# A change to a kernel

A Trainium2 kernel in raw Bass. Each change is traced through the code before it is run; then its result is given, and at the end why.

## The inputs

From the reference program:

~~~python
kernel_name = 'mk_adaln_d2_jaxref_r8_3477c4'
~~~

The reference program's inputs, by name, type and shape:

~~~text
L0_attn_x: float32 [8, 512, 128]
L0_attn_Wq: float32 [128, 128]
L0_attn_bq: float32 [128]
L0_attn_Wk: float32 [128, 128]
L0_attn_bk: float32 [128]
L0_attn_Wv: float32 [128, 128]
L0_attn_bv: float32 [128]
L0_attn_Wo: float32 [128, 128]
L0_attn_bo: float32 [128]
L0_attn_conv_w: float32 [8, 1, 3]
L0_attn_conv_b: float32 [8]
L0_ffn_g1: float32 [128]
L0_ffn_be1: float32 [128]
L0_ffn_mix_w: float32 [128, 128]
L0_ffn_mix_b: float32 [128]
L0_ffn_g2: float32 [128]
L0_ffn_be2: float32 [128]
L0_ffn_router_w: float32 [128, 8]
L0_ffn_w1: float32 [8, 128, 512]
L0_ffn_b1: float32 [8, 512]
L0_ffn_w2: float32 [8, 512, 128]
L0_ffn_b2: float32 [8, 128]
L0_c: float32 [8, 128]
L0_wmod: float32 [128, 768]
L1_attn_in_proj_w: float32 [512, 128]
L1_attn_conv_w: float32 [256, 1, 4]
L1_attn_conv_b: float32 [256]
L1_attn_x_proj_w: float32 [288, 256]
L1_attn_dt_proj_w: float32 [256, 256]
L1_attn_dt_proj_b: float32 [256]
L1_attn_A_log: float32 [256, 16]
L1_attn_D: float32 [256]
L1_attn_out_proj_w: float32 [128, 256]
L1_ffn_router_w: float32 [128, 8]
L1_ffn_router_b: float32 [8]
L1_ffn_w_c_fc: float32 [8, 128, 512]
L1_ffn_b_c_fc: float32 [8, 1, 512]
L1_ffn_w_gate: float32 [8, 128, 512]
L1_ffn_b_gate: float32 [8, 1, 512]
L1_ffn_w_c_proj: float32 [8, 512, 128]
L1_ffn_b_c_proj: float32 [8, 1, 128]
L1_c: float32 [8, 128]
L1_wmod: float32 [128, 768]
~~~

## The kernel

This version passes the check below. Parts that the changes do not touch are left out, as marked.

~~~python
from contextlib import ExitStack
import numpy as np
import concourse.bass as bass
from concourse import mybir
from concourse.alu_op_type import AluOpType as ALU
F32, BF16, F16, I32, U32 = mybir.dt.float32, mybir.dt.bfloat16, mybir.dt.float16, mybir.dt.int32, mybir.dt.uint32
ACT = mybir.ActivationFunctionType
AX = mybir.AxisListType
B, S, D = 8, 512, 128
P = 128
NT = S // P
HEADS, HD = 8, 16
TOPK = int(S * 0.2)
SCALE = 0.25 * 1.25
W_LO, W_HI = 25.0, 31.0
E, F = 8, 512
FC = F // P
DI, NS = 256, 16
DC = DI // P
CAP = int(1.2 * 2 * S // E)
SLOTS = E * CAP
CHUNKS = (SLOTS + P - 1) // P
PICKS = 2 * NT
LN_EPS = 1e-5
BIG = 1e30
Q_PART = (0, 0, 0, 1, 1, 1, 2, 2)
K_PART = (0, 1, 2, 0, 1, 2, 0, 1)
TILES = NT * HEADS
GROUPS = 4
GT = TILES // GROUPS
ZT = TILES // 2
GUESS = 0.8725
SIGNS = (8, 14, 14, 0)
SLOPE = 1.0 / 140.0
ROUNDS = len(SIGNS)
WIN_LO, WIN_HI = TOPK - 8, TOPK - 1
MIDDLE = (WIN_LO + WIN_HI) / 2.0
FAR = 30.0
STEEP = 125.0
FULL = (TOPK + 7) // 8
PERIOD = 309.9
TIMETABLE = {
# ... lines 43 to 73 left out
    def __init__(self, sem, per, unit, lag, fresh):
        self.sem, self.per, self.unit, self.lags = sem, per, unit, lag if isinstance(lag, tuple) else (lag,)
        self.when, self.fresh = [], fresh
    def up(self, ins):
        ins.then_inc(self.sem, self.unit)
        self.fresh.append(self)
        return ins
    def reached(self, end):
        self.when.append(end + self.lags[len(self.when) % len(self.lags)])
    def at(self, b, i=0):
        assert b * self.per + i >= 0
        return self.sem, (b * self.per + i + 1) * self.unit
    def known(self, value):
        n = value // self.unit
        return self.when[n - 1] if n <= len(self.when) else None
    def all(self, b):
        return self.at(b, self.per - 1)
class Own:
    def __init__(self, eng, sem):
        self.eng, self.sem, self.n = eng, sem, 0
    def up(self, ins):
        ins.then_inc(self.sem, 1)
        self.n += 1
        return self.n
    def settle(self):
        self.eng.wait_ge(self.sem, self.n)
def build_program(nc, A, out):
    with ExitStack() as ctx:
        emit(nc, ctx, A, out)
def emit(nc, ctx, A, out):
    sb = lambda name, shape, dt=F32: ctx.enter_context(nc.sbuf_tensor(name, shape, dt))
    ps = lambda name, shape, dt=F32: ctx.enter_context(nc.psum_tensor(name, shape, dt))
    pe, act, dve, pool, sp = nc.tensor, nc.scalar, nc.vector, nc.gpsimd, nc.sync
    sem = lambda name: ctx.enter_context(nc.semaphore("s_" + name))
    fresh, signals = [], {}
    def sig(name, per=1, unit=1, lag=None):
        one = Signal(sem(name), per, unit, lag or (0.1 if unit == 1 else 2.8), fresh)
        signals[one.sem.name] = one
        return one
    od, oa = Own(dve, sem("dve")), Own(act, sem("act"))
# ... lines 114 to 125 left out
    slots = nc.dram_tensor("slots", (SLOTS + PICKS * P, D), F32, kind="Internal").ap()
    results = nc.dram_tensor("results", (CHUNKS * P, D), F32, kind="Internal").ap()
    places = sb("places", [P, 8 * FULL])
    EARLY = (("Wq", [P, P]), ("Wk", [P, P]), ("Wv", [P, P]), ("WoA", [P, P]), ("WoB", [P, P]), ("Wo", [P, P]),
             ("bq", [P, 1]), ("bk", [P, 1]), ("bv", [P, 1]), ("bo", [P, 1]), ("attn_cb", [P, 1]), ("attn_cw", [P, 3]),
             ("cT", [P, 2, B]), ("A_log", [P, DC, NS]))
    LATER = (("mix_w", [P, P]), ("g1", [P, 1]), ("be1", [P, 1]), ("g2", [P, 1]), ("be2", [P, 1]), ("mix_b", [P, 1]),
# ... lines 133 to 146 left out
    WF = [sb(f"WF_{s}", [P, F]) for s in range(2)]; WG = [sb(f"WG_{s}", [P, F]) for s in range(2)]
    WP = [sb(f"WP_{s}", [P, FC, D]) for s in range(2)]
# ... lines 149 to 151 left out
    def up_at(b, layer, e):
        return upw[e % 2].at(b, (e // 2, 4 + 2 * (e // 2) + 1)[layer])
    def down_at(b, layer, e):
        return downw[e % 2].at(b, 4 * layer + e // 2)
    def sp_up_weights(m):
        layer, e = m // E % 2, m % E
        if m >= 2 * E * B:
            return
        for t, name in (((W1, "w1"),), ((WF, "wfc"), (WG, "wgate")))[layer]:
            upw[e % 2].up(sp.dma_start(t[e % 2][:], A[name][e]))
    def sp_down_weights(m):
        layer, e = m // E % 2, m % E
        if m >= 2 * E * B:
            return
        downw[e % 2].up(sp.dma_start(WP[e % 2][:], A[("w2", "wproj")[layer]][e]))
    class Space:
        def __init__(self, name, norms):
            self.nrm = sb(name + "_nrm", [P, NT, D])
            self.stats = sb(name + "_stats", [P, NT, 6]); self.mv = sb(name + "_mv", [P, NT, 2])
            self.rstd = sb(name + "_rstd", [P, NT]); self.vpe = sb(name + "_vpe", [P, NT])
            self.hT = sb(name + "_hT", [P, S])
            self.c = [sb(f"{name}_c{i}", [P, S]) for i in range(3)]
            self.bank = [ps(f"ps_{name}{i}", [P, S]) for i in range(4)]
            self.norms = norms
            self.var, self.rooted = sig(name + "_var", norms), sig(name + "_rooted", norms)
            self.normal, self.turned = sig(name + "_normal", norms * NT), sig(name + "_turned", norms)
            self.normed = sig(name + "_normed", norms)
    att, rest = Space("att", 1), Space("rest", 5)
    in_tiles = lambda t: t[:].rearrange("p (a b) -> p a b", b=P)
    xr = [sb(f"xr{i}", [P, NT, D]) for i in range(3)]
    xin, sent = [sig(f"xin{i}", 1, 16) for i in range(3)], sig("sent", 1, 16)
    z16 = sb("z16", [P, ZT, S], F16)
    wmod = z16[:].rearrange("p i t -> p (i t)").bitcast(F32)[:, 0:12 * P].rearrange("p (l n) -> p l n", l=2)
    QT = sb("QT", [P, S]); KT = sb("KT", [P, S])
    both_parts = sb("both_parts", [P, 2, 3, S], BF16)
    parts, parts2 = both_parts[:, 0], both_parts[:, 1]
    qk = sb("qk", [P, 2, HEADS, S], BF16)
    qs, ks = qk[:, 0], qk[:, 1]
    Vp = sb("Vp", [P, NT, HEADS, 32])
    Qpad = sb("Qpad", [P, NT, HEADS, 4, HD], BF16)
    gsum = sb("gsum", [P, S])
    wmask = sb("wmask", [P, TILES, S], BF16)
    zs = [z16[:].rearrange("p i t -> p (i t)").bitcast(F32)[:, n * S:(n + 1) * S] for n in range(6)]
    prob, tsc, pT = zs[0:2], zs[2:4], [t.rearrange("p (a b) -> p a b", b=P) for t in zs[4:6]]
    CTX = 12
    ctx_ = z16[:, CTX:].rearrange("p i t -> p (i t)").bitcast(F32).rearrange("p (a t) -> p a t", a=2)
    best = [sb(f"best{u}", [P, 8 * FULL]) for u in range(2)]; pick = sb("pick", [P, 8 * FULL])
    general = att.c[0]
    lent = [both_parts[:].rearrange("p a b t -> p (a b t)"), att.nrm[:].rearrange("p j d -> p (j d)"), att.hT[:], gsum[:],
            att.c[1][:], att.c[0][:]]
    z_at = [z16[:, i, :] for i in range(ZT)]
    for t in lent:
        t = t.bitcast(F16)
        z_at += [t[:, n:n + S] for n in range(0, t.shape[1], S)]
    assert len(z_at) == TILES
    tc, lo_tc, hi_tc, d_tc = (sb(n, [P, 2, TILES]) for n in ("tc", "lo_tc", "hi_tc", "d_tc"))
    g_ = {n: sb("g_" + n, [P, TILES]) for n in ("tn", "r", "rank", "v", "bad")}
    gi = {n: sb("gi_" + n, [P, 1, TILES], I32) for n in ("over", "under")}
    flagf = sb("flagf", [1, TILES + 1]); flag = sb("flag", [1, TILES + 1], I32)
    row_ms, row_scale = sb("row_ms", [P, TILES]), sb("row_scale", [P, TILES])
    km = sb("km", [P, 1]); gram = sb("gram", [P, P])
    pool_pad = sb("pool_pad", [P, S + 2])
    mx, nmx, rsum, rrec = (sb(n, [P, NT, HEADS]) for n in ("mx", "nmx", "rsum", "rrec"))
    rexp = sb("rexp", [P, HEADS, 32]); och = sb("och", [P, 2, P])
    k_ps, q_ps, v_ps, kt, qt = sig("k_ps"), sig("q_ps"), sig("v_ps"), sig("kt"), sig("qt")
    centred, kturned, krows, gram_ps, gramd = sig("centred"), sig("kturned"), sig("krows"), sig("gram_ps"), sig("gramd")
    qturned, gq_ps, qgq, len_ps, lens, roots = sig("qturned"), sig("gq_ps"), sig("qgq"), sig("len_ps"), sig("lens"), sig("roots")
    splitted, bounced, stacked = sig("splitted", 3), sig("bounced", 9, 16, 3.5), sig("stacked", 14, 16, (4.2, 5.2, 6.2, 6.7, 7.2, 7.7, 8.3, 8.7, 9.2, 9.6, 9.8, 4.2, 5.2, 5.9))
    qread, qcut, vkept = sig("qread", NT), sig("qcut", NT), sig("vkept", NT)
    raw, zed = sig("raw", TILES), sig("zed", TILES)
    aim, signed, counted = sig("aim", ROUNDS), sig("signed", sum(SIGNS)), sig("counted")
    tallied, ranked = sig("tallied"), sig("ranked")
    below, masked, weighed, gathered = sig("below", TILES), sig("masked", TILES), sig("weighed", TILES), sig("gathered", TILES)
    summed, folded, keyed = sig("summed", GROUPS), sig("folded", GROUPS), sig("keyed", GROUPS)
    pooled, pool_ps, padded = sig("pooled"), sig("pool_ps"), sig("padded")
    scored, emph, expd = sig("scored", TILES), sig("emph", TILES), sig("expd", TILES)
    pturned, carried, mixed = sig("pturned", TILES), sig("carried", TILES), sig("mixed", TILES)
    shared, shareT, chosen, divided = sig("shared", NT), sig("shareT", NT), sig("chosen", NT), sig("divided", NT)
    proj_ps, projected, outT, attended = sig("proj_ps"), sig("projected"), sig("outT"), sig("attended")
    sil2, gat2, hfc2, hg2 = (sb(n, [P, 2, S]) for n in ("sil", "gat", "hfc", "hg"))
    sil, gat, hfc, hg = ([t[:, u] for u in range(2)] for t in (sil2, gat2, hfc2, hg2))
    cbs = [sb(f"cbs{i}", [P, S]) for i in range(4)]
    sm = {n: sb("sm_" + n, [P, NT, E]) for n in ("lg", "p", "t", "oh1", "oh2", "c")}
    sv = {n: sb("sv_" + n, [P, NT]) for n in ("m", "s", "r", "v1", "v2", "p1", "p2")}
    CT = rest.c[0][0:E]
    cols = sb("cols", [P, 4, DC, S])
    cpart = sb("cpart", [3 * 32, S], BF16); cmid = sb("cmid", [3 * 32, S], BF16)
    cres = sb("cres", [3 * 32, S])
    oh12 = sb("oh12", [P, PICKS, E], BF16)
    at_f = sb("at_f", [P, PICKS, E]); beyond = sb("beyond", [P, PICKS], I32)
    slot, goes = sb("slot", [P, PICKS], U32), sb("goes", [P, PICKS], U32)
    flat = lambda t: t[:].rearrange("p u t -> p (u t)")
    room = cols[:].rearrange("p n c t -> p (n c t)")
    tokT, resT = room[:, 0:CHUNKS * P], room[:, 2 * CHUNKS * P:3 * CHUNKS * P]
    rowsS = room[:, CHUNKS * P:2 * CHUNKS * P].rearrange("p (c d) -> p c d", d=D)
    back = room[:, 0:PICKS * P].rearrange("p (m d) -> p m d", d=D)
    wide = FC * CAP
    prods = [flat(hg2)[:, 0:wide], flat(gat2)[:, 0:wide]]
# ... lines 250 to 256 left out
    spreadsBC = nc.dram_tensor("spreads", (2 * NS, S), F32, kind="Internal").ap()
# ... lines 258 to 290 left out
        built.up(pool.affine_select(out=ident[:], in_=ident[:], compare_op=ALU.not_equal, fill=1.0, base=0,
                                    pattern=[[-1, P]], channel_multiplier=1))
# ... lines 293 to 295 left out
        built.up(pool.affine_select(out=ob, in_=ob, compare_op=ALU.is_ge, fill=0.0, base=0,
                                    pattern=[[-HD, HEADS], [0, HD]], channel_multiplier=1)); pool.wait_ge(*built.at(0, 4))
        built.up(pool.affine_select(out=ob, in_=ob, compare_op=ALU.is_ge, fill=0.0, base=HD - 1,
                                    pattern=[[HD, HEADS], [0, HD]], channel_multiplier=-1))
# ... lines 300 to 302 left out
        built.up(pool.affine_select(out=minus_big[:], in_=minus_big[:], compare_op=ALU.not_equal, fill=-BIG, base=0,
                                    pattern=[[-1, P]], channel_multiplier=1))
# ... lines 305 to 313 left out
        built.up(pool.affine_select(out=upto[:], in_=upto[:], compare_op=ALU.is_ge, fill=0.0, base=0,
                                    pattern=[[1, P]], channel_multiplier=-1))
        built.up(pool.iota(spare[:], pattern=[[P, PICKS]], base=SLOTS, channel_multiplier=1))
    def pool_one_hots():
        hot.up(pool.memset(onehot[:], 0.0)); pool.wait_ge(*hot.at(0, 0))
        hot.up(pool.memset(stacker[:], 0.0)); pool.wait_ge(*hot.at(0, 1))
        for a in range(3):
            hot.up(pool.affine_select(out=onehot[:], in_=onehot[:], compare_op=ALU.not_equal, fill=1.0, base=-32 * a,
                                      pattern=[[-1, E], [0, P]], channel_multiplier=1)); pool.wait_ge(*hot.at(0, 2 + 2 * a))
            hot.up(pool.affine_select(out=stacker[:], in_=stacker[:], compare_op=ALU.not_equal, fill=1.0, base=32 * a,
                                      pattern=[[-1, 96]], channel_multiplier=1)); pool.wait_ge(*hot.at(0, 3 + 2 * a))
    def act_setup():
        act.wait_ge(*loaded.all(0))
        siluc.up(act.activation(wts["cT"][:], wts["cT"][:], ACT.Silu))
        siluc.up(act.activation(Aneg[:], wts["A_log"][:], ACT.Exp))
    def pe_setup():
        pe.wait_ge(*loaded.all(0))
        pe.wait_ge(*siluc.at(0, 0))
        for l in range(2):
            for j in range(6):
                mm = pe.matmul(att.bank[l][:, j * B:(j + 1) * B], wmod[:, l, j * P:(j + 1) * P], wts["cT"][:, l, :], start=True, stop=True)
            modp.up(mm)
        bop.up(pe.matmul(att.bank[3][:, 0:1], wts["Wo"][:], wts["bv"][:], start=True, stop=True))
    def dve_setup():
# ... lines 338 to 347 left out
        for l in range(2):
# ... lines 349 to 353 left out
            od.up(dve.tensor_scalar(sgn[:], modT[l][:], 0.0, 2.0, ALU.is_ge, ALU.mult)); od.settle()
            od.up(dve.tensor_scalar(sgn[:], sgn[:], 1.0, None, ALU.subtract)); od.settle()
            od.up(dve.tensor_tensor(stA[:], modT[l][:], sgn[:], ALU.mult)); od.settle()
            od.up(dve.tensor_scalar(stA[:], stA[:], 0.25, None, ALU.max)); od.settle()
            od.up(dve.tensor_tensor(modT[l][:, :, 2:3], stA[:, :, 2:3], sgn[:, :, 2:3], ALU.mult))
            ready.up(dve.tensor_tensor(modT[l][:, :, 5:6], stA[:, :, 5:6], sgn[:, :, 5:6], ALU.mult))
# ... lines 360 to 378 left out
    def dve_late():
        gbs.up(dve.tensor_scalar(gbh[:], modT[1][:, :, 5], 0.5, None, ALU.mult))
        dve.wait_ge(*turnedP.at(0))
        gbs.up(dve.tensor_tensor(gbb[:], modT[1][:, :, 5:6].broadcast_to([P, B, E]),
                                 rest.bank[0][:, 0:E].rearrange("p (a e) -> p a e", a=1).broadcast_to([P, B, E]), ALU.mult))
        yield 0.4
        yield turnedP.at(0, 1)
# ... lines 386 to 392 left out
    def started(eng):
        eng.wait_ge(*built.all(0))
        eng.wait_ge(*cleared.all(0))
        eng.wait_ge(*ready.all(0))
        eng.wait_ge(*loaded.all(0))
    def pe_norm(w, b, k, bank, whole=False):
        for j in range(NT):
            n = k * NT + (NT - 1 if whole else j)
            yield w.normal.at(b, n)
            pe.wait_ge(*w.normal.at(b, n))
            mm = pe.transpose(in_tiles(bank)[:, j, :], w.nrm[:, j, :], ident[:])
        w.turned.up(mm)
        yield 1.32
    def act_norm(w, b, k, bank, scale, shift, dst):
        yield w.turned.at(b, k)
        act.wait_ge(*w.turned.at(b, k))
        w.normed.up(act.activation(dst[:], bank[:], ACT.Identity, bias=shift, scale=scale))
        yield 0.81
    def dve_norm(w, b, k, src):
# ... lines 412 to 423 left out
        for j in range(NT):
            w.normal.up(dve.tensor_scalar(w.nrm[:, j, :], src[:, j, :], w.mv[:, j, 0:1], w.rstd[:, j:j + 1],
                                          ALU.subtract, ALU.mult))
            yield 0.36
    def pool_norm(w, b, k):
        yield w.var.at(b, k)
        pool.wait_ge(*w.var.at(b, k))
        w.rooted.up(pool.tensor_tensor(w.rstd[:], w.vpe[:], halfs[:, 0:NT], ALU.pow))
        yield 1.06
    def dve_split(src, dst, res, last):
        od.up(dve.tensor_copy(dst[:, 0, :], src)); od.settle()
        od.up(dve.tensor_tensor(res, src, dst[:, 0, :], ALU.subtract)); od.settle()
        od.up(dve.tensor_copy(dst[:, 1, :], res)); od.settle()
        last.up(dve.tensor_tensor(dst[:, 2, :], res, dst[:, 1, :], ALU.subtract))
    def sp_bounce(b, n, src, k):
        yield splitted.at(b, k)
        sp.wait_ge(*splitted.at(b, k))
        for a in range(3):
            bounced.up(sp.dma_start(A["bounce"][n, a].rearrange("d (h t) -> h d t", h=HEADS), src[:, a, :]))
            yield 0.45
    def sp_stack_k():
        for c in range(0, 8, 3):
            here = K_PART[c:c + 3]
            stacked.up(sp.dma_start(ks[c * HD:(c + len(here)) * HD].rearrange("p h t -> p (h t)"),
                                    A["bounce"][0, 0:len(here)].rearrange("a d x -> (a d) x")))
            yield 0.45
# ... lines 450 to 472 left out
    def prepare_banks(b):
        return att.bank if b == 0 else 4 * (att.bank[1],)
# ... lines 475 to 528 left out
    def pe_values(b):
        bank = prepare_banks(b)[2]
        for j in range(NT):
            mm = pe.matmul(bank[:, j * P:(j + 1) * P], att.hT[:, j * P:(j + 1) * P], wts["Wv"][:], start=True, stop=True)
        v_ps.up(mm)
        yield 0.55
    def pe_turn_q(b):
        bank = prepare_banks(b)[0]
        for j in range(NT):
            mm = pe.transpose(in_tiles(bank)[:, j, :], QT[:, j * P:(j + 1) * P], ident[:])
        qturned.up(mm)
        yield 0.70
# ... lines 541 to 558 left out
    def pool_prepare(b):
        yield from pool_norm(att, b, 0)
        yield lens.at(b)
        pool.wait_ge(*lens.at(b))
        roots.up(pool.tensor_tensor(row_scale[:], row_ms[:], halfs[:], ALU.pow))
        yield 1.20
    def dve_rows(b):
        yield xin[b % 3].at(b // 3)
        dve.wait_ge(*xin[b % 3].at(b // 3))
        if b:
            yield counted.at(b - 1)
            dve.wait_ge(*counted.at(b - 1))
        yield from dve_norm(att, b, 0, xr[b % 3])
    def dve_values(b):
        bank = prepare_banks(b)[2]
        yield v_ps.at(b)
        dve.wait_ge(*v_ps.at(b))
        for j in range(NT):
            vkept.up(dve.tensor_copy(Vp[:, j, :, 0:HD], bank[:, j * P:(j + 1) * P].rearrange("p (h d) -> p h d", d=HD)))
            yield 0.26
    def dve_prepare(b):
# ... lines 580 to 611 left out
        dve.wait_ge(*len_ps.at(b))
        lens.up(dve.tensor_scalar(row_ms[:], bk[3][:, 0:TILES], (S * W_LO) ** 2 / S, 2.0 ** -40, ALU.mult, ALU.max))
        yield 0.25
        yield qturned.at(b)
# ... lines 616 to 622 left out
        for j in range(NT):
            qread.up(dve.tensor_tensor(qres[:, j], qrow[:, j], Qpad[:, j, :, 0], ALU.subtract))
            yield 0.26
        yield qread.all(b)
# ... lines 627 to 632 left out
        for j in range(NT):
            qcut.up(dve.tensor_tensor(Qpad[:, j, :, 2], qres[:, j], Qpad[:, j, :, 1], ALU.subtract))
            yield 0.27
        yield from dve_guess(b)
        if b:
            yield from dve_values(b)
    def pe_raw(i, bank, stop):
        j, h = i % NT, i // NT
        return pe.matmul(bank[:], qs[:, h, j * P:(j + 1) * P], ks[:, h, :], start=True, stop=stop)
    def pe_refill(b):
        for i in range(TILES):
            if i >= 3:
                yield zed.at(b, i - 3)
                pe.wait_ge(*zed.at(b, i - 3))
            elif b:
                free = (projected.at(b - 1), vkept.all(b), attended.at(b - 1))[i]
                yield free
                pe.wait_ge(*free)
            raw.up(pe_raw(i, att.bank[i % 3], True))
            yield 0.40
    def act_refill(b):
        yield roots.at(b)
        act.wait_ge(*roots.at(b))
        if b:
            yield mixed.all(b - 1)
            act.wait_ge(*mixed.all(b - 1))
        for i in range(TILES):
            if b and i == CTX:
                yield proj_ps.at(b - 1)
                act.wait_ge(*proj_ps.at(b - 1))
            if b and i == ZT:
                yield outT.at(b - 1)
                act.wait_ge(*outT.at(b - 1))
            if i == TILES - 2:
                yield qcut.all(b)
                act.wait_ge(*qcut.all(b))
            yield raw.at(b, i)
            act.wait_ge(*raw.at(b, i))
            zed.up(act.activation(z_at[i], att.bank[i % 3][:], ACT.Copy, scale=row_scale[:, i:i + 1]))
            yield 0.63
    def act_search(b):
        for k in range(ROUNDS):
            for n in range(SIGNS[k]):
                i = TILES - 1 - n
                if n == 0:
                    yield aim.at(b, k)
                    act.wait_ge(*aim.at(b, k))
                if k == 0:
                    yield zed.at(b, i)
                    act.wait_ge(*zed.at(b, i))
                signed.up(act.activation(wmask[:, i, :], z_at[i], ACT.Sign, scale=-1.0, bias=tc[:, 0, i:i + 1],
                                         accum_out=tc[:, 1, i:i + 1]))
                yield 0.73
    def dve_search(b):
        v = {n: w[:] for n, w in g_.items()}
        t, c, tl, cl = tc[:, 0], tc[:, 1], lo_tc[:, 0], lo_tc[:, 1]
        over, under = gi["over"][:, 0], gi["under"][:, 0]
        over2, under2 = (gi[n][:].broadcast_to([P, 2, TILES]) for n in ("over", "under"))
        for k in range(ROUNDS):
            last = k == ROUNDS - 1
            od.settle()
            yield aim.at(b, k)
            dve.wait_ge(*aim.at(b, k))
            for i in range(TILES - SIGNS[k]):
                if k == 0:
                    yield zed.at(b, i)
                    dve.wait_ge(*zed.at(b, i))
                od.up(dve.tensor_scalar(wmask[:, i, :], z_at[i], tc[:, 0, i:i + 1], None, ALU.is_ge, ALU.add,
                                        accum_out=tc[:, 1, i:i + 1]))
                yield 0.67
            if SIGNS[k]:
                by_act = tc[:, 1, TILES - SIGNS[k]:]
                yield signed.at(b, sum(SIGNS[:k + 1]) - 1)
                dve.wait_ge(*signed.at(b, sum(SIGNS[:k + 1]) - 1))
                od.up(dve.tensor_scalar(by_act, by_act, -0.5, S / 2.0, ALU.mult, ALU.add))
                yield 0.26
            od.settle()
            od.up(dve.tensor_scalar(over, c, WIN_HI + 0.5, None, ALU.is_gt))
            yield 0.26
            od.up(dve.tensor_scalar(under, c, WIN_LO - 0.5, None, ALU.is_lt))
            yield 0.22
            od.settle()
            if last:
                counted.up(dve.tensor_tensor(v["bad"], over, under, ALU.max))
                yield 0.21
                continue
            od.up(dve.copy_predicated(lo_tc[:], over2, tc[:]))
            yield 0.25
            od.up(dve.copy_predicated(hi_tc[:], under2, tc[:]))
            yield 0.25
            if k < 1:
                od.up(dve.tensor_scalar(v["tn"], c, -MIDDLE, SLOPE, ALU.add, ALU.mult)); od.settle()
                yield 0.22
                od.up(dve.tensor_tensor(v["tn"], v["tn"], t, ALU.add)); od.settle()
                yield 0.22
            else:
                od.settle()
                od.up(dve.tensor_tensor(d_tc[:], lo_tc[:], hi_tc[:], ALU.subtract)); od.settle()
                yield 0.24
                od.up(dve.reciprocal(v["r"], d_tc[:, 1])); od.settle()
                yield 0.24
                od.up(dve.scalar_tensor_tensor(v["r"], cl, -MIDDLE, v["r"], ALU.add, ALU.mult)); od.settle()
                yield 0.22
                od.up(dve.tensor_tensor(v["r"], v["r"], d_tc[:, 0], ALU.mult)); od.settle()
                yield 0.22
                od.up(dve.tensor_tensor(v["tn"], tl, v["r"], ALU.subtract)); od.settle()
                yield 0.22
            od.up(dve.copy_predicated(t, over, v["tn"])); od.settle()
            yield 0.24
            aim.up(dve.copy_predicated(t, under, v["tn"]))
            yield 0.24
    xbank, sums = att.bank[0:3], att.bank[3]
    def pe_choice(b):
        yield counted.at(b)
        pe.wait_ge(*counted.at(b))
        tallied.up(pe.matmul(sums[0:1, 0:TILES], ones_col[:], g_["bad"][:], start=True, stop=True))
        yield 0.12
        yield ranked.at(b)
        pe.wait_ge(*ranked.at(b))
        m = 0
        for i in range(TILES + 3):
            if i < TILES:
                if i >= 3:
                    yield masked.at(b, i - 3)
                    pe.wait_ge(*masked.at(b, i - 3))
                pe_raw(i, xbank[i % 3], False)
                yield 0.40
                below.up(pe.matmul(xbank[i % 3][:], minus_big[:], wmask[:, i, :], start=False, stop=True))
                yield 0.33
            if i > GT and i % GT == 2:
                g = i // GT - 1
                yield summed.at(b, g)
                pe.wait_ge(*summed.at(b, g))
                folded.up(pe.matmul(sums[32 * g:32 * (g + 1), :], fold[:], gsum[:], start=True, stop=True))
                yield 1.09
            while m < min(i - 1, TILES) and (m == 0 or m % GT or i >= m + 3):
                j, h = m % NT, m // NT
                o = 64 * (h % 2)
# ... lines 771 to 779 left out
    def act_choice(b, g):
        yield gathered.at(b, (g + 1) * GT - 1)
        act.wait_ge(*gathered.at(b, (g + 1) * GT - 1))
        if g:
            yield folded.at(b, g - 1)
            act.wait_ge(*folded.at(b, g - 1))
        summed.up(act.activation(gsum[:], sums[:], ACT.Copy))
        yield 0.64
    def dve_rare(ins, n):
        ins.then_inc(s_rare, 1)
        dve.wait_ge(s_rare, n)
        return n + 1
    def dve_ranks(b):
        over = gi["over"][:, 0]
        yield tallied.at(b)
        dve.wait_ge(*tallied.at(b))
# ... lines 796 to 802 left out
        with dve.If(rare > 0):
            n = dve_rare(dve.copy_predicated(tc[:, 0], over, hi_tc[:, 0]), 1)
            n = dve_rare(dve.copy_predicated(tc[:, 1], over, hi_tc[:, 1]), n)
            n = dve_rare(dve.tensor_scalar(tc[:, 1], tc[:, 1], 0.0, None, ALU.max), n)
            for i in range(TILES):
                n = dve_rare(dve.tensor_scalar(wmask[:, i, :], z_at[i], tc[:, 0, i:i + 1], None, ALU.is_ge), n)
            dve.sem_clear(s_rare)
        ranked.up(dve.tensor_scalar(g_["rank"][:], tc[:, 1], -1.0, float(TOPK), ALU.mult, ALU.add))
        yield 0.30
    def dve_choice(b):
        yield from dve_ranks(b)
        picked = {}
        for i in range(TILES + 3):
            if 0 <= i - 1 < TILES:
                dve.wait_ge(od.sem, picked[i - 1])
                masked.up(dve.scalar_tensor_tensor(wmask[:, i - 1, :], xbank[(i - 1) % 3][:], g_["v"][:, i - 1:i], wmask[:, i - 1, :],
                                                   ALU.is_ge, ALU.add))
                yield 0.78
            if i < TILES:
                u = i % 2
                yield below.at(b, i)
                dve.wait_ge(*below.at(b, i))
                if i - 2 in picked:
                    dve.wait_ge(od.sem, picked[i - 2])
                od.up(dve.max(best[u][:, 0:8], xbank[i % 3][:]))
                yield 0.62
                bad = dve.value_load(flag[0:1, i:i + 1], min_val=0, max_val=P)
                if i == 0:
                    yield ranked.at(b)
                    dve.wait_ge(*ranked.at(b))
                od.settle()
                picked[i] = od.up(dve.scalar_tensor_tensor(pick[:, 8 * u:8 * u + 8], places[:, 0:8], g_["rank"][:, i:i + 1], best[u][:, 0:8],
                                                           ALU.is_equal, ALU.mult, accum_out=g_["v"][:, i:i + 1]))
                yield 0.32
                with dve.If(bad > 0):
                    od.settle()
                    n = dve_rare(dve.tensor_copy(general[:], xbank[i % 3][:]), 1)
                    for r in range(FULL):
                        n = dve_rare(dve.max(best[u][:, 8 * r:8 * r + 8], general[:]), n)
                        if r < FULL - 1:
                            n = dve_rare(dve.match_replace(general[:], best[u][:, 8 * r:8 * r + 8], general[:], -BIG), n)
                    n = dve_rare(dve.scalar_tensor_tensor(pick[:], places[:], g_["rank"][:, i:i + 1], best[u][:], ALU.is_equal, ALU.mult,
                                                          accum_out=g_["v"][:, i:i + 1]), n)
                    dve.sem_clear(s_rare)
            if i > GT and i % GT == 2:
                g = i // GT - 1
                ch = slice(32 * g, 32 * (g + 1))
                yield folded.at(b, g)
                dve.wait_ge(*folded.at(b, g))
                keyed.up(dve.tensor_tensor(att.c[2][ch, :], KT[ch, :], sums[ch, :], ALU.mult))
                yield 0.72
    def pool_choice(b, g):
        lo, hi = g * GT, (g + 1) * GT
        for i in range(lo, hi + 2):
            if lo <= i - 1 < hi:
                yield masked.at(b, i - 1)
                pool.wait_ge(*masked.at(b, i - 1))
                weighed.up(pool.tensor_scalar(wmask[:, i - 1, :], wmask[:, i - 1, :], W_HI - W_LO, W_LO, ALU.mult, ALU.add))
                yield 0.67
    def dve_guess(b):
        for w, n, v in ((lo_tc, 0, -FAR), (lo_tc, 1, MIDDLE + STEEP * (FAR + GUESS)), (hi_tc, 0, FAR), (hi_tc, 1, MIDDLE - STEEP * (FAR - GUESS))):
            od.up(dve.memset(w[:, n, :], v))
        aim.up(dve.memset(tc[:, 0, :], GUESS))
        yield 0.3
    def pe_rescale(b):
        yield pooled.at(b)
        pe.wait_ge(*pooled.at(b))
        pool_ps.up(pe.matmul(att.bank[0][:], ones_block[:], att.c[0][:], start=True, stop=True))
        yield 1.09
    def act_rescale(b):
        yield pool_ps.at(b)
        act.wait_ge(*pool_ps.at(b))
        padded.up(act.activation(pool_pad[:, 1:S + 1], att.bank[0][:], ACT.Copy))
        yield 0.64
    def dve_rescale(b):
        c0, c1, c2 = att.c
        cw = wts["attn_cw"]
        for g in range(GROUPS):
            yield keyed.at(b, g)
            dve.wait_ge(*keyed.at(b, g))
        pooled.up(dve.tensor_copy(c0[:], c2[:]))
        yield 0.46
        yield bounced.at(b, 5)
        dve.wait_ge(*bounced.at(b, 5))
        yield padded.at(b)
        dve.wait_ge(*padded.at(b))
        od.settle()
        od.up(dve.tensor_scalar(c0[:], pool_pad[:, 0:S], cw[:, 0:1], wts["attn_cb"][:], ALU.mult, ALU.add)); od.settle()
        yield 0.59
        od.up(dve.scalar_tensor_tensor(c1[:], pool_pad[:, 1:S + 1], cw[:, 1:2], c0[:], ALU.mult, ALU.add)); od.settle()
        yield 0.79
        od.up(dve.scalar_tensor_tensor(c2[:], pool_pad[:, 2:S + 2], cw[:, 2:3], c1[:], ALU.mult, ALU.add)); od.settle()
        yield 0.79
        od.up(dve.tensor_tensor(c1[:], KT[:], c2[:], ALU.mult)); od.settle()
        yield 0.73
        dve_split(c1[:], parts, c0[:], splitted)
        yield 2.34
    lbank, tbank, obank = att.bank[0], att.bank[2], att.bank[3]
    def pe_normalise(b, j):
        yield shared.at(b, j)
        pe.wait_ge(*shared.at(b, j))
        if j:
            yield chosen.at(b, j - 1)
            pe.wait_ge(*chosen.at(b, j - 1))
        for a in range(2):
            mm = pe.transpose(obank[:, (2 + a) * P:(3 + a) * P], rexp[:, 4 * a:4 * a + 4, :].rearrange("p h d -> p (h d)"), ident[:])
        shareT.up(mm)
        yield 0.66
# ... lines 911 to 970 left out
    def dve_softmax(b):
        for i in range(TILES + 4):
            if i < TILES:
# ... lines 974 to 979 left out
                emph.up(dve.tensor_tensor_reduce(tsc[u], lbank[:], wmask[:, h * NT + j, :], 1.0 / W_LO, -BIG, ALU.mult,
                                                 ALU.max, mx[:, j, h:h + 1]))
                yield 0.74
            if i >= 3 and (i - 3) % HEADS == HEADS - 1:
# ... lines 984 to 990 left out
                yield 0.23
                shared.up(dve.tensor_copy(rexp[:, :, 0:HD], rrec[:, j].rearrange("p (h a) -> p h a", a=1).broadcast_to([P, HEADS, HD])))
                yield 0.68
                yield shareT.at(b, j)
# ... lines 995 to 1018 left out
    def act_project(b):
        yield proj_ps.at(b)
        act.wait_ge(*proj_ps.at(b))
        projected.up(act.activation(gsum[:], att.bank[0][:], ACT.Identity, bias=gbo[:, b:b + 1], scale=modT[0][:, b, 2:3]))
        yield 0.82
    def dve_project(b):
        yield outT.at(b)
        dve.wait_ge(*outT.at(b))
        attended.up(dve.tensor_tensor(xr[b % 3][:], xr[b % 3][:], in_tiles(tbank), ALU.add))
        yield 0.72
    def pe_turn(src, bank):
        for j in range(NT):
            mm = pe.transpose(in_tiles(bank)[:, j, :], src[:, j, :], ident[:])
        return mm
    def pe_add(b, n):
        yield out0.at(b, n)
        pe.wait_ge(*out0.at(b, n))
        turned_back.up(pe_turn(in_tiles(rest.c[0]), rest.bank[1]))
        yield 1.25
    def dve_add(b, n):
        yield turned_back.at(b, 2 + n)
        dve.wait_ge(*turned_back.at(b, 2 + n))
        added.up(dve.tensor_tensor(xr[b % 3][:], xr[b % 3][:], in_tiles(rest.bank[1]), ALU.add))
        yield 0.72
    def dve_split_stacked(src, last):
        od.up(dve.tensor_copy(cpart[:], src)); od.settle()
        od.up(dve.tensor_tensor(cres[:], src, cpart[:], ALU.subtract)); od.settle()
        od.up(dve.tensor_copy(cmid[:], cres[:])); od.settle()
        od.up(dve.tensor_copy(cpart[32:64], cmid[32:64]))
        last.up(dve.tensor_tensor(cpart[64:96], cres[64:96], cmid[64:96], ALU.subtract))
    def pe_spread(e, bank):
        return pe.matmul(bank[:], onehot[:, e, :], cpart[:], start=True, stop=True)
    def pe_close(bank):
        return pe.matmul(bank[:], zero_bf[:, 0:P], zero_bf[:], start=False, stop=True)
    def bcast(v):
        return v[:].rearrange("p (j a) -> p j a", a=1).broadcast_to([P, NT, E])
    def dve_first_max(src, oh, vmax, scratch):
        od.up(dve.tensor_reduce(vmax[:], src[:], AX.X, ALU.max)); od.settle()
        od.up(dve.tensor_tensor(scratch[:], src[:], bcast(vmax), ALU.is_equal)); od.settle()
        od.up(dve.tensor_tensor(scratch[:], scratch[:], iota_rev[:], ALU.mult)); od.settle()
        od.up(dve.tensor_reduce(sv["m"][:], scratch[:], AX.X, ALU.max)); od.settle()
        od.up(dve.tensor_tensor(oh[:], scratch[:], bcast(sv["m"]), ALU.is_equal)); od.settle()
    def pe_router(name, bank):
        for j in range(NT):
            mm = pe.matmul(bank[:, j * E:(j + 1) * E], rest.hT[:, j * P:(j + 1) * P], wts[name][:], start=True, stop=True)
        return mm
# ... lines 1065 to 1101 left out
    def act_mixture0(b):
        c0, c1, c2 = rest.c
        mod = modT[0][:, b]
        yield from act_norm(rest, b, 0, side, mod[:, 4:5], mod[:, 3:4], c1)
        yield from act_norm(rest, b, 1, side, wts["g1"][:], wts["be1"][:], c0)
        yield from act_norm(rest, b, 2, side, wts["g2"][:], wts["be2"][:], rest.hT)
        yield expl.at(b, 0)
        act.wait_ge(*expl.at(b, 0))
        expld.up(act.activation(sm["p"][:], sm["t"][:], ACT.Exp))
        yield 0.27
    def dve_mixture0(b):
        c0, c1, c2 = rest.c
        yield attended.at(b)
        dve.wait_ge(*attended.at(b))
        if b:
            yield shares.at(b - 1)
# ... lines 1118 to 1134 left out
        dve.wait_ge(*lg_ps.at(b, 0))
        od.up(dve.tensor_reduce(sv["m"][:], logits0, AX.X, ALU.max)); od.settle()
        yield 0.23
        expl.up(dve.tensor_tensor(sm["t"][:], logits0, bcast(sv["m"]), ALU.subtract))
        yield 0.23
        yield expld.at(b, 0)
# ... lines 1141 to 1148 left out
        yield 1.10
        od.up(dve.tensor_tensor(sm["lg"][:], sm["p"][:], sm["oh1"][:], ALU.subtract)); od.settle()
        yield 0.23
        dve_first_max(sm["lg"], sm["oh2"], sv["v2"], sm["t"])
# ... lines 1153 to 1229 left out
    def dve_experts0(b):
        c0, c1, c2 = rest.c
        yield y0.at(b)
        dve.wait_ge(*y0.at(b))
        od.up(dve.tensor_tensor(c0[:], rest.bank[3][:], c2[:], ALU.add)); od.settle()
        yield 0.73
        out0.up(dve.tensor_scalar(c0[:], c0[:], modT[0][:, b, 5:6], None, ALU.mult))
        yield 0.53
        yield from dve_add(b, 0)
# ... lines 1239 to 1316 left out
        softe.up(act.activation(e, e, ACT.Exp, scale=-1.0))
# ... lines 1318 to 1322 left out
    def dve_mamba(b):
# ... lines 1324 to 1347 left out
        od.settle()
        soft.up(dve.scalar_tensor_tensor(e, v, -1.0, v, ALU.mult, ALU.max))
        yield 1.27
        yield softe.at(b)
        dve.wait_ge(*softe.at(b))
        od.up(dve.tensor_scalar(q, e, 1.0, None, ALU.add)); od.settle()
        yield 0.73
        od.up(dve.scalar_tensor_tensor(q, q, 1.0, e, ALU.subtract, ALU.subtract)); od.settle()
        yield 1.27
        od.up(dve.scalar_tensor_tensor(q, v, 0.0, q, ALU.max, ALU.subtract)); od.settle()
        yield 1.27
        yield logged.at(b)
# ... lines 1360 to 1365 left out
    def pool_mamba(b):
        yield from pool_norm(rest, b, 3)
        yield conved.at(b, DC - 1)
        pool.wait_ge(*conved.at(b, DC - 1))
        zeroed.up(pool.memset(rest.c[2][:], 0.0))
        yield 0.57
    def sp_mamba(b):
# ... lines 1373 to 1378 left out
        for s in range(NS):
            if s >= 4:
                yield inputs.at(b, DC * (s - 4) + 1)
                sp.wait_ge(*inputs.at(b, DC * (s - 4) + 1))
            spreadB[s % 4].up(sp.dma_start(cbs[s % 4][:], spreadsBC[s:s + 1].broadcast_to([P, S])))
            yield 0.45
            if s >= 3:
                yield seen.at(b, DC * (s - 3) + 1)
                sp.wait_ge(*seen.at(b, DC * (s - 3) + 1))
            spreadC[s % 3].up(sp.dma_start(ccs[s % 3][:], spreadsBC[NS + s:NS + s + 1].broadcast_to([P, S])))
            yield 0.45
    turns = [(s, k) for s in range(NS) for k in range(DC)]
# ... lines 1391 to 1493 left out
    def pe_mixture1(b):
# ... lines 1495 to 1504 left out
        for m in range(PICKS - 1):
            n = PICKS - 1 - m
            mm = pe.matmul(bk[1][:, (m + 1) * E:PICKS * E], ones_bf[:], oh12[:, m:m + 1, :].broadcast_to([P, n, E]),
                           start=False, stop=m == PICKS - 2)
        counts1.up(mm)
# ... lines 1510 to 1512 left out
        for n, bank in enumerate(bk[0:3]):
# ... lines 1514 to 1525 left out
        for n, bank in enumerate(bk[0:3]):
# ... lines 1527 to 1531 left out
    def dve_mixture1(b):
# ... lines 1533 to 1538 left out
        dve.wait_ge(*lg_ps.at(b, 1))
        od.up(dve.tensor_tensor(sm["lg"][:], logits, wts["router1_b"][:].rearrange("p (a e) -> p a e", a=1).broadcast_to([P, NT, E]), ALU.add)); od.settle()
        yield 0.23
        dve_first_max(sm["lg"], oh1, sv["v1"], sm["t"])
# ... lines 1543 to 1548 left out
        yield 0.23
        expl.up(dve.tensor_tensor(sv["s"][:], sv["v2"][:], sv["v1"][:], ALU.subtract))
        yield 0.19
        yield counts1.at(b)
        dve.wait_ge(*counts1.at(b))
        at = bk[1][:, 0:PICKS * E].rearrange("p (m e) -> p m e", e=E)
        od.up(dve.scalar_tensor_tensor(at_f[:], at, float(CAP), oh12[:], ALU.is_gt, ALU.mult)); od.settle()
        yield 0.25
        with nc.allow_low_precision(reason="whole numbers"):
# ... lines 1558 to 1569 left out
        yield 0.21
        routed.up(dve.copy_predicated(goes[:], beyond[:], spare[:]))
        yield 0.21
        yield expld.at(b, 1)
# ... lines 1574 to 1580 left out
    def pool_mixture1(b):
        yield from pool_norm(rest, b, 4)
        yield routed.at(b, 1)
        pool.wait_ge(*routed.at(b, 1))
        if b == 0:
            yield wiped.all(0)
            pool.wait_ge(*wiped.all(0))
        for m in range(PICKS):
            sent_in.up(pool.indirect_dma_start(slots, bass.IndirectOffsetOnAxis(ap=goes[:, m:m + 1], axis=0),
                                               rest.nrm[:, m % NT, :], None))
            yield 1.00
    def sp_mixture1(b):
        yield sent_in.all(b)
        sp.wait_ge(*sent_in.all(b))
        slotted.up(sp.dma_start(rowsS, slots[0:CHUNKS * P].rearrange("(c p) d -> p c d", p=P)))
        yield 0.45
# ... lines 1597 to 1698 left out
    def dve_finish(b):
        yield fetched.all(b)
        dve.wait_ge(*fetched.all(b))
        x = xr[b % 3]
        for i, p in enumerate(("p1", "p2")):
            for j in range(NT):
                done = (od if i == 0 else out1).up(dve.scalar_tensor_tensor(x[:, j, :], back[:, i * NT + j, :], sv[p][:, j:j + 1], x[:, j, :],
                                                                             ALU.mult, ALU.add))
                yield 0.32
            if i == 0:
                od.settle()
    def pool_finish(b):
        yield stored.at(b)
        pool.wait_ge(*stored.at(b))
        for m in range(PICKS):
            fetched.up(pool.indirect_dma_start(back[:, m, :], None, results, bass.IndirectOffsetOnAxis(ap=slot[:, m:m + 1], axis=0)))
            yield 1.00
    def sp_finish(b):
        yield res_rows.all(b)
        sp.wait_ge(*res_rows.all(b))
        stored.up(sp.dma_start(results.rearrange("(c p) d -> p c d", p=P), rowsS))
        yield 0.45
        yield out1.all(b)
        sp.wait_ge(*out1.all(b))
        sent.up(sp.dma_start(out[b].rearrange("(j p) d -> p j d", p=P), xr[b % 3][:]))
        yield 0.45
    def sp_rows():
        for b in range(1, B):
            if b >= 3:
                yield sent.at(b - 3)
                sp.wait_ge(*sent.at(b - 3))
            xin[b % 3].up(sp.dma_start(xr[b % 3][:], A["x"][b].rearrange("(j p) d -> p j d", p=P)))
            yield 0.45
    def sp_ups():
        for m in range(2 * E * B - 2):
            b, layer, e = m // (2 * E), m // E % 2, m % E
            used = (up0, up1)[layer].at(b, FC * e + FC - 1)
            yield used
            sp.wait_ge(*used)
            sp_up_weights(m + 2)
            yield 0.9 if (m + 2) // E % 2 else 0.45
    def sp_downs():
        for m in range(2 * E * B - 2):
            b, layer, e = m // (2 * E), m // E % 2, m % E
            used = down1.at(b, e) if layer else down0.at(b, FC * e + FC - 1)
            yield used
            sp.wait_ge(*used)
            sp_down_weights(m + 2)
            yield 0.45
    every = range(B)
    def pe_prepares():
        for b in every:
            yield from pe_prepare(b)
    def act_prepares():
        for b in every:
            yield from act_prepare(b)
    def dve_prepares():
        for b in every:
            yield from dve_rows(b)
            yield from dve_prepare(b)
    def pe_attention():
        for b in every:
            yield from pe_rescale(b)
            yield from pe_softmax(b)
            yield from pe_project(b)
    def act_attention():
        for b in every:
            yield from act_search(b)
            yield from act_rescale(b)
            yield from act_softmax(b)
            yield from act_project(b)
    def dve_attention():
        for b in every:
            yield from dve_search(b)
            yield from dve_rescale(b)
            yield from dve_softmax(b)
            yield from dve_project(b)
    def pool_attention():
        for b in every:
            yield from pool_prepare(b)
    def sp_attention():
        for b in every:
            yield from sp_stack(b)
    def pe_refills():
        for b in every:
            yield stacked.at(b, 10)
            pe.wait_ge(*stacked.at(b, 10))
            yield qread.all(b)
            pe.wait_ge(*qread.all(b))
            yield from pe_refill(b)
    def act_refills():
        for b in every:
            yield from act_refill(b)
    def pe_choices():
        for b in every:
            yield from pe_choice(b)
    def act_choices():
        for b in every:
            for g in range(GROUPS):
                yield from act_choice(b, g)
    def dve_choices():
        for b in every:
            yield from dve_choice(b)
    def pool_choices():
        for b in every:
            for g in range(GROUPS):
                yield from pool_choice(b, g)
    def pe_rest():
        yield late.all(0)
        pe.wait_ge(*late.all(0))
        yield hot.all(0)
        pe.wait_ge(*hot.all(0))
        yield from pe_late()
        for b in every:
            yield from pe_experts0(b)
            yield from pe_mamba(b)
            yield from pe_states(b)
            yield from pe_mixture1(b)
            yield from pe_experts1(b)
    def pe_mixtures():
        yield late.all(0)
        pe.wait_ge(*late.all(0))
        for b in every:
            yield from pe_mixture0(b)
    def act_mixtures():
        yield late.all(0)
        act.wait_ge(*late.all(0))
        for b in every:
            yield from act_mixture0(b)
    def dve_mixtures():
        yield gbs.at(0, 1)
        for b in every:
            yield from dve_mixture0(b)
    def act_rest():
        yield late.all(0)
        act.wait_ge(*late.all(0))
        for b in every:
            yield from act_experts0(b)
            yield from act_mamba(b)
            yield from act_states(b)
            yield from act_mixture1(b)
            yield from act_experts1(b)
    def dve_rest():
        yield late.all(0)
        dve.wait_ge(*late.all(0))
        yield turnedP.at(0)
        yield from dve_late()
        for b in every:
            yield from dve_experts0(b)
            yield from dve_mamba(b)
            yield from dve_states(b)
            yield from dve_mixture1(b)
            yield from dve_experts1(b)
    def pool_rest():
        pool_one_hots()
        yield 20.0
        for b in every:
            yield from pool_experts0(b)
            yield from pool_mamba(b)
            yield from pool_states(b)
            yield from pool_mixture1(b)
    def pool_mixtures():
        for b in every:
            for k in range(3):
                yield from pool_norm(rest, b, k)
    def dve_finishes():
        for b in every:
            yield from dve_finish(b)
    def pool_finishes():
        for b in every:
            yield from pool_finish(b)
    def sp_finishes():
        for b in every:
            yield from sp_finish(b)
    def sp_rest():
        for b in every:
            yield from sp_mamba(b)
            yield from sp_mixture1(b)
    def weave(threads):
        done = [0.0] * len(threads)
        clock = {name: 0.0 for name, _, _ in threads}
        heads = {t: 0.0 for t in range(len(threads))}
        needs = {}
        for one in fresh:
            one.reached(0.0)
        fresh.clear()
        def due(t):
            work, marks = TIMETABLE[threads[t][1]]
            b = min(int(done[t] / work), B - 1)
            part = (done[t] / work - b) * (len(marks) - 1)
            i = min(int(part), len(marks) - 2)
            return b * PERIOD + marks[i] + (marks[i + 1] - marks[i]) * (part - i)
        while heads:
            best = None
            for t, ready in heads.items():
                name = threads[t][0]
                if t in needs:
                    at = signals[needs[t][0].name].known(needs[t][1])
                    if at is None:
                        continue
                    ready = max(ready, at)
                start, place = max(clock[name], ready), due(t)
                if best is None or start < best[0] - NEAR or (start < best[0] + NEAR and place < best[1]):
                    best = start, place, t
            start, _, t = best
            name, _, work = threads[t]
            said = next(work, None)
            if said is None:
                del heads[t]
            elif isinstance(said, float):
                needs.pop(t, None)
                start += said
                clock[name] = heads[t] = start
                done[t] += said
            else:
                needs[t], heads[t] = said, start
            for one in fresh:
                one.reached(start)
            fresh.clear()
    NEAR = 0.097
# ... lines 1919 to 1932 left out
def kernel(**inputs):
    import concourse.bacc as bacc
    from concourse.bass_utils import run_bass_kernel_spmd
    a = {k: np.asarray(v) for k, v in inputs.items()}
    col = lambda v: np.ascontiguousarray(v.reshape(P, 1))
    chunks = lambda v, n: np.ascontiguousarray(v.reshape(n, P, *v.shape[1:]).swapaxes(0, 1))
# ... lines 1939 to 1942 left out
    data = {
        "x": np.concatenate([a["L0_attn_x"], a["L0_attn_x"][:1]]),
        "Wq": a["L0_attn_Wq"], "Wk": a["L0_attn_Wk"], "Wv": a["L0_attn_Wv"], "Wo": a["L0_attn_Wo"],
        "WoA": padded[0], "WoB": padded[1], "mix_w": a["L0_ffn_mix_w"],
        "bq": col(a["L0_attn_bq"]), "bk": col(a["L0_attn_bk"]), "bv": col(a["L0_attn_bv"]), "bo": col(a["L0_attn_bo"]),
        "g1": col(a["L0_ffn_g1"]), "be1": col(a["L0_ffn_be1"]), "g2": col(a["L0_ffn_g2"]), "be2": col(a["L0_ffn_be2"]),
# ... lines 1949 to 1964 left out
    }
    data = {k: np.ascontiguousarray(v) for k, v in data.items()}
    nc = bacc.Bacc("TRN2", target_bir_lowering=False, num_devices=1)
    aps = {k: nc.dram_tensor("in_" + k, v.shape, mybir.dt.from_np(v.dtype), kind="ExternalInput").ap() for k, v in data.items()}
    aps["bounce"] = nc.dram_tensor("bounce", (2, 3, HD, HEADS * S), BF16, kind="Internal").ap()
    out = nc.dram_tensor("out", (B, S, D), F32, kind="ExternalOutput").ap()
    build_program(nc, aps, out)
    r = run_bass_kernel_spmd(nc, [{"in_" + k: v for k, v in data.items()}], core_ids=[0])
    return r.results[0]["out"]
~~~

## The check

Each version is built for the chip and then run in the instruction-level simulator with its race detector on. The run must end, and the outputs must be finite and agree with the reference within bounds. A version can fail by a data race, a semaphore race, a deadlock, NaN or inf, wrong values, a read of memory that it has not written, or a refusal by the build. The simulator fills memory that was never written with NaN and refuses most reads of bytes that still belong to an earlier tile.

## Change 1, to the kernel above

~~~diff
--- before.py
+++ after.py
@@ -204,9 +204,11 @@
         t = t.bitcast(F16)
         z_at += [t[:, n:n + S] for n in range(0, t.shape[1], S)]
     assert len(z_at) == TILES
-    tc, lo_tc, hi_tc, d_tc = (sb(n, [P, 2, TILES]) for n in ("tc", "lo_tc", "hi_tc", "d_tc"))
+    tc, hi_tc = (sb(n, [P, 2, TILES]) for n in ("tc", "hi_tc"))
+    lo_tc, d_tc = (att.bank[3][:, o:o + 2 * TILES].rearrange("p (a t) -> p a t", a=2) for o in (4 * TILES, 6 * TILES))
     g_ = {n: sb("g_" + n, [P, TILES]) for n in ("tn", "r", "rank", "v", "bad")}
-    gi = {n: sb("gi_" + n, [P, 1, TILES], I32) for n in ("over", "under")}
+    gi = {n: att.bank[3][:, o:o + TILES].bitcast(I32).rearrange("p (a t) -> p a t", a=1)
+          for n, o in (("over", 9 * TILES), ("under", 10 * TILES))}
     flagf = sb("flagf", [1, TILES + 1]); flag = sb("flag", [1, TILES + 1], I32)
     row_ms, row_scale = sb("row_ms", [P, TILES]), sb("row_scale", [P, TILES])
     km = sb("km", [P, 1]); gram = sb("gram", [P, P])
@@ -687,7 +689,7 @@
         v = {n: w[:] for n, w in g_.items()}
         t, c, tl, cl = tc[:, 0], tc[:, 1], lo_tc[:, 0], lo_tc[:, 1]
         over, under = gi["over"][:, 0], gi["under"][:, 0]
-        over2, under2 = (gi[n][:].broadcast_to([P, 2, TILES]) for n in ("over", "under"))
+        over2, under2 = (gi[n].broadcast_to([P, 2, TILES]) for n in ("over", "under"))
         for k in range(ROUNDS):
             last = k == ROUNDS - 1
             od.settle()
@@ -706,6 +708,13 @@
                 dve.wait_ge(*signed.at(b, sum(SIGNS[:k + 1]) - 1))
                 od.up(dve.tensor_scalar(by_act, by_act, -0.5, S / 2.0, ALU.mult, ALU.add))
                 yield 0.26
+            if k == 0:
+                if b:
+                    yield attended.at(b - 1)
+                    dve.wait_ge(*attended.at(b - 1))
+                for n, w in ((0, -FAR), (1, MIDDLE + STEEP * (FAR + GUESS))):
+                    od.up(dve.memset(lo_tc[:, n, :], w))
+                yield 0.14
             od.settle()
             od.up(dve.tensor_scalar(over, c, WIN_HI + 0.5, None, ALU.is_gt))
             yield 0.26
@@ -713,21 +722,21 @@
             yield 0.22
             od.settle()
             if last:
-                counted.up(dve.tensor_tensor(v["bad"], over, under, ALU.max))
+                counted.up(dve.scalar_tensor_tensor(v["bad"], c, WIN_HI + 0.5, under, ALU.is_gt, ALU.max))
                 yield 0.21
                 continue
-            od.up(dve.copy_predicated(lo_tc[:], over2, tc[:]))
+            od.up(dve.copy_predicated(lo_tc, over2, tc[:]))
             yield 0.25
             od.up(dve.copy_predicated(hi_tc[:], under2, tc[:]))
             yield 0.25
             if k < 1:
-                od.up(dve.tensor_scalar(v["tn"], c, -MIDDLE, SLOPE, ALU.add, ALU.mult)); od.settle()
+                od.up(dve.tensor_scalar(d_tc[:, 0], c, -MIDDLE, SLOPE, ALU.add, ALU.mult)); od.settle()
                 yield 0.22
-                od.up(dve.tensor_tensor(v["tn"], v["tn"], t, ALU.add)); od.settle()
+                od.up(dve.tensor_tensor(v["tn"], d_tc[:, 0], t, ALU.add)); od.settle()
                 yield 0.22
             else:
                 od.settle()
-                od.up(dve.tensor_tensor(d_tc[:], lo_tc[:], hi_tc[:], ALU.subtract)); od.settle()
+                od.up(dve.tensor_tensor(d_tc, lo_tc, hi_tc[:], ALU.subtract)); od.settle()
                 yield 0.24
                 od.up(dve.reciprocal(v["r"], d_tc[:, 1])); od.settle()
                 yield 0.24
@@ -860,8 +869,8 @@
                 weighed.up(pool.tensor_scalar(wmask[:, i - 1, :], wmask[:, i - 1, :], W_HI - W_LO, W_LO, ALU.mult, ALU.add))
                 yield 0.67
     def dve_guess(b):
-        for w, n, v in ((lo_tc, 0, -FAR), (lo_tc, 1, MIDDLE + STEEP * (FAR + GUESS)), (hi_tc, 0, FAR), (hi_tc, 1, MIDDLE - STEEP * (FAR - GUESS))):
-            od.up(dve.memset(w[:, n, :], v))
+        for n, v in ((0, FAR), (1, MIDDLE - STEEP * (FAR - GUESS))):
+            od.up(dve.memset(hi_tc[:, n, :], v))
         aim.up(dve.memset(tc[:, 0, :], GUESS))
         yield 0.3
     def pe_rescale(b):
~~~

### Trace

1. Hunks in order.
   - Declarations: `tc` and `hi_tc` stay in SBUF. `lo_tc` and `d_tc` become views of `att.bank[3]`, columns 128-191 and 192-255 (TILES = 32). `over` and `under` become I32 views at columns 288-319 and 320-351.
   - `over2, under2`: `[:]` is dropped before `broadcast_to`.
   - `dve_search`, k == 0: a wait on `attended.at(b - 1)` for b > 0 and two memsets of `lo_tc`.
   - Last round: `bad` is computed from `c` and `under`.
   - `copy_predicated(lo_tc, ...)`; the k < 1 step goes through `d_tc[:, 0]`; the subtract into `d_tc` loses its `[:]`.
   - `dve_guess`: only `hi_tc` is seeded, then `tc`.

2. Ranges and shapes. Column 352 × 4 = 1408 bytes, inside the 2048-byte bank. The four ranges are disjoint, and disjoint from 0-31, which `bk[3][:, 0:TILES]` and `sums[0:1, 0:TILES]` use. The views are [P, 2, 32] and [P, 1, 32]; `gi["over"][:, 0]` gives [P, 32] in both `dve_search` and `dve_ranks`. `att` is built before these lines, so the name exists. All elements are 4 bytes wide, the only width the Trainium skill's PSUM page allows VectorE to write there without loss. SBUF use shrinks.

3. Does any Vector instruction now take two tensor inputs from PSUM? The same page says the second would be read as zeros. One at a time:
   - `copy_predicated(lo_tc, over2, tc[:])`: mask in PSUM, data in SBUF, output in PSUM. One PSUM input.
   - `copy_predicated(hi_tc[:], under2, tc[:])`: mask only.
   - `tensor_scalar(d_tc[:, 0], c, ...)`: SBUF in. Next, `d_tc[:, 0]` with `t`: one.
   - `tensor_tensor(d_tc, lo_tc, hi_tc[:])`: one, as `hi_tc` stayed in SBUF.
   - `reciprocal(v["r"], d_tc[:, 1])`: one. `cl` with `v["r"]`: one. `v["r"]` with `d_tc[:, 0]`: one. `tl` with `v["r"]`: one.
   - `copy_predicated(t, over, v["tn"])`, and the `under` form: mask only.
   - `bad`: `c` in SBUF, `under` in PSUM. The old `tensor_tensor(over, under)` would have had two; it is gone.
   - Rare branch: `copy_predicated(tc[:, 0], over, hi_tc[:, 0])`: mask only.
   Every printed use has one. GpSimd and DMA touch none of these names in the printed lines.

4. Is `bad` the same number? Old: max(c > 31-window bound, under). With WIN_HI = TOPK - 1 = 101, the new form is `(c > 101.5) max under`. Equal for every c, the int 0 or 1 being converted on read. `over` is still written in the last round, which `dve_ranks` needs.

5. Who seeds `lo_tc` before its first read? Round 0 of batch 0: memset row 0 to -30 and row 1 to its constant, `od.settle()`, `over`, `under`, `od.settle()`, then the predicated copy. The first full read is `d_tc = lo - hi` at k = 1, after another settle. `d_tc[:, 1]` is first written there, and the reciprocal follows its settle. `tc[:, 1]` is filled by the counts of round 0 (24 on Vector, 8 on Scalar) before use. Nothing reads unwritten bytes.

6. Same-engine ordering. The Trainium skill warns that a Vector read after write needs a semaphore. In round 0: memsets → settle; `over`/`under` → settle; `d_tc[:, 0]` → settle → `tn` → settle. Rounds 1 and 2 settle after the predicated copies, then after each step. Round 3: `over`, `under`, settle, then `counted`. Each dependency crosses a settle, so the PSUM move adds none uncovered.

7. Does PE or Scalar touch bank 3 while `dve_search(b)` runs? A collision counts by bank and quadrant, so disjoint columns would not excuse it. `pe_refill` uses `att.bank[i % 3]`: banks 0, 1, 2. For b ≥ 1 `prepare_banks` returns bank 1 four times, so the next batch's preparation never reaches bank 3. For b = 0, bank 3 carries the lengths: `lens` waits on `len_ps`, `roots` on `lens`, `zed` on `roots`, and the search waits on `zed`. Of the PE work of that preparation, `pe_turn_q` on bank 0 and `pe_values` on bank 2 are printed. `pe_prepare` and `act_prepare` are partly left out and are not guessed at. `rest` owns its own four banks.

8. The previous batch's softmax uses `obank = att.bank[3]`. Take b = 3: `dve_attention` has already run `dve_project(2)`, which waits on `outT` of batch 2; PE reaches that after its softmax, and `act_project(2)` lies after `act_softmax(2)`. The first bank 3 access of search(3) comes after the added wait on `attended.at(2)`. That increment stands earlier in the same Vector thread, so the wait cannot close a cycle, and for b = 0 it is skipped. Seeding in `dve_guess(b + 1)`, which can run beside softmax(b), would have hit `obank`; those memsets are exactly what moved.

9. After the search, does PE overwrite live data? `pe_choice` waits on `counted.at(b)`. The last `lo_tc` and `d_tc` accesses are in k = 2, settled; `over` is settled; `under` is read by the counted instruction itself. `tallied` writes row 0, columns 0-31 with start=True, which clears written bits but no data, so `over` at 288 survives. The rare branch reads it after `tallied`, with `dve_rare` waiting on each instruction, and `ranked` follows. PE waits on `ranked` before the bank is gathered into or `folded` writes all 512 columns. Afterwards `lo_tc` is garbage, but the next batch seeds it again after `attended`, while `over`, `under` and `d_tc` are rewritten before reading.

10. Written bits: could Vector values leak into `gathered`? Vector writes do not alter the bits, and the bank held stale softmax data at this point anyway. The gather lines 771-779 are left out; no printed line depends on bank 3 being zero after the previous batch's output. `act_choice` copies all of `sums`, and these Vector values are finite, so this adds no NaN source.

11. Schedule: the new `yield 0.14` shifts the weave slightly; `yield 0.3` in the guess is unchanged. Ordering rests on semaphores, and `hi_tc` seeded by the guess is covered by the settles before its first update. No increment of `counted`, `aim` or `attended` changed in number.

12. Forecast: a pass. The riskiest new access is the pair of `lo_tc` memsets in bank 3 right after the previous batch's softmax output; `dve.wait_ge(*attended.at(b - 1))` closes it, and `ranked` closes the late read of `over`. Remaining doubt sits in the omitted preparation and rank lines and in predicated copies with PSUM operands.

Verdict before the run: it passes the check (chance of passing: 82 in 100).

### Result

The version passed the check. It also gave the right result on a Trainium2 chip.

## Why change 1 passed

A near version was refused by the build:

~~~text
AssertionError: copy_predicated: mask and data cannot both be in PSUM; an instruction reads at most one non-scalar input from PSUM (copy one to SBUF first)
  line 1933, in emit: weave([("pe", "pe_rest", pe_rest()), ("act", "act_rest", act_rest()), ("dve", "dve_rest", dve_rest()),
  line 1916, in weave: said = next(work, None)
  line 1783, in dve_attention: yield from dve_search(b)
  line 751, in dve_search: od.up(dve.copy_predicated(t, over, v["tn"])); od.settle()
~~~

From that version to this one:

~~~diff
--- before.py
+++ after.py
@@ -207,6 +207,5 @@
     tc, hi_tc = (sb(n, [P, 2, TILES]) for n in ("tc", "hi_tc"))
     lo_tc, d_tc = (att.bank[3][:, o:o + 2 * TILES].rearrange("p (a t) -> p a t", a=2) for o in (4 * TILES, 6 * TILES))
-    g_ = {n: sb("g_" + n, [P, TILES]) for n in ("r", "rank", "v", "bad")}
-    g_["tn"] = att.bank[3][:, 8 * TILES:9 * TILES]
+    g_ = {n: sb("g_" + n, [P, TILES]) for n in ("tn", "r", "rank", "v", "bad")}
     gi = {n: att.bank[3][:, o:o + TILES].bitcast(I32).rearrange("p (a t) -> p a t", a=1)
           for n, o in (("over", 9 * TILES), ("under", 10 * TILES))}
@@ -688,6 +687,5 @@
                 yield 0.73
     def dve_search(b):
-        v = {n: w[:] for n, w in g_.items() if n != "tn"}
-        v["tn"] = g_["tn"]
+        v = {n: w[:] for n, w in g_.items()}
         t, c, tl, cl = tc[:, 0], tc[:, 1], lo_tc[:, 0], lo_tc[:, 1]
         over, under = gi["over"][:, 0], gi["under"][:, 0]
@@ -725,5 +723,5 @@
             od.settle()
             if last:
-                counted.up(dve.tensor_tensor(v["bad"], over, under, ALU.max))
+                counted.up(dve.scalar_tensor_tensor(v["bad"], c, WIN_HI + 0.5, under, ALU.is_gt, ALU.max))
                 yield 0.21
                 continue
@@ -733,7 +731,7 @@
             yield 0.25
             if k < 1:
-                od.up(dve.tensor_scalar(v["tn"], c, -MIDDLE, SLOPE, ALU.add, ALU.mult)); od.settle()
+                od.up(dve.tensor_scalar(d_tc[:, 0], c, -MIDDLE, SLOPE, ALU.add, ALU.mult)); od.settle()
                 yield 0.22
-                od.up(dve.tensor_tensor(v["tn"], v["tn"], t, ALU.add)); od.settle()
+                od.up(dve.tensor_tensor(v["tn"], d_tc[:, 0], t, ALU.add)); od.settle()
                 yield 0.22
             else:
~~~

The easiest break was an instruction with two tensor inputs from PSUM. The Trainium skill's PSUM page says VectorE then reads the second as zeros, and the builder's message states the same limit. With `over` and `under` in `att.bank[3]`, the data of `dve.copy_predicated(t, over, v["tn"])` must come from SBUF. `sb("g_" + n, [P, TILES])` for "tn" keeps it there.

The near version set `g_["tn"] = att.bank[3][:, 8 * TILES:9 * TILES]`, so mask and data were both in PSUM, and the build refused exactly that line. The round 0 product may sit in PSUM as `d_tc[:, 0]`, because the next instruction pairs it with `t` in SBUF.

The near version also kept `dve.tensor_tensor(v["bad"], over, under, ALU.max)`, two PSUM inputs in the last round; the build stopped in an earlier round, so this line was not run. Here `c` in SBUF replaces `over`, with the same truth value.

Sharing the bank holds by order, from the code: `dve.wait_ge(*attended.at(b - 1))` precedes the seeds of `lo_tc`, PE waits on `counted` before `tallied`, and on `ranked` before the later bank 3 work.

The trace in hindsight. The forecast was right. Step 3 decided it, with steps 8 and 9 for the shared bank.
Step 2, "the only width": the skill lists narrower VectorE forms that land right.
Step 3, "Every printed use has one": `tensor_scalar(d_tc[:, 0], c, ...)` has none.
Step 4, "c > 31-window bound": the bound is 101 + 0.5 = 101.5.
Step 6, "Each dependency crosses a settle": the last write of `t` is covered by `dve.wait_ge(*aim.at(b, k))`.
Step 10, "stale softmax data": in batch 0 no softmax had run.
Steps 7 and 10 leaned on left-out preparation and gather lines. The result settles that doubt and the one about predicated copies with PSUM operands.

To carry over. When Vector operands move from SBUF to PSUM, list every instruction that reads them and count its tensor inputs in PSUM, the mask of `copy_predicated` included; then check who else uses that bank between the first write and the last read.
